# Moving one attention head's neighbour dot product into the spread stage, carried as an extra column of each edge row, with lanes and scores sharing one buffer

A Trainium2 kernel in raw Bass, reviewed for correctness before it was run.

## The reference

~~~python
import numpy as np
import jax
import jax.numpy as jnp
def _softmax(x, axis=-1):
    return jax.nn.softmax(x, axis=axis)
def _gelu(x):
    return jax.nn.gelu(x, approximate=True)
def _silu(x):
    return jax.nn.silu(x)
def _sigmoid(x):
    return jax.nn.sigmoid(x)
def _layernorm(x, axis=-1, eps=1e-05):
    m = jnp.mean(x, axis=axis, keepdims=True)
    v = jnp.var(x, axis=axis, keepdims=True)
    return (x - m) / jnp.sqrt(v + eps)
def _scatter_add(tgt, idx, src, axis=0):
    return tgt.at[idx].add(src)
def _segment_sum(src, seg, n):
    return jax.ops.segment_sum(src, seg, n)
kernel_name = 'mk_gnn_resnorm_d2_gnn_r8_538fb1'
def setup_inputs(seed: int=0):
    np.random.seed(seed)
    _w = jnp.asarray
    def _rec_inputs():
        import jax
        import jax.numpy as jnp
        _gk = jax.random.key(seed)
        x = -0.0005121 + 1.001 * jax.random.normal(jax.random.fold_in(_gk, 1), (6250, 64), jnp.float32)
        _s = jax.random.randint(jax.random.fold_in(_gk, 2), (100000,), 0, 6250, jnp.int32)
        _d = jax.random.randint(jax.random.fold_in(_gk, 3), (100000,), 0, 6250, jnp.int32)
        _loop = jnp.arange(6250, dtype=jnp.int32)
        src = jnp.concatenate([_s, _d, _loop])
        dst = jnp.concatenate([_d, _s, _loop])
        _o = jnp.argsort(dst, stable=True)
        src = src[_o]
        dst = dst[_o]
        edge_attr_64 = -5.3897e-05 + 0.999841 * jax.random.normal(jax.random.fold_in(_gk, 11), (206250, 64), jnp.float32)
        return (x, src, dst, edge_attr_64)
    x, src, dst, edge_attr_64 = _rec_inputs()
    def _L0_gnn_setup():
        import jax, jax.numpy as jnp
        import numpy as np
        N_NODES = 6250
        N_EDGES = 50000
        DIM = 64
        HEADS = 4
        BN_EPS = 1e-05
        def glorot(key, shape, fan_in, fan_out):
            std = np.sqrt(6.0 / (fan_in + fan_out))
            return jax.random.uniform(key, shape, jnp.float32, -std, std)
        def segment_softmax(a, seg, num_segments):
            m = jax.ops.segment_max(a, seg, num_segments=num_segments)
            e = jnp.exp(a - m[seg])
            s = jax.ops.segment_sum(e, seg, num_segments=num_segments)
            return e / (s[seg] + 1e-16)
        key = jax.random.key(seed)
        ks = jax.random.split(key, 6)
        x = jax.random.normal(ks[0], (N_NODES, DIM), jnp.float32)
        edge_attr = jax.random.normal(ks[1], (N_EDGES, DIM), jnp.float32)
        edge_index = jax.random.randint(ks[2], (2, N_EDGES), 0, N_NODES, jnp.int64)
        W = glorot(ks[3], (2 * DIM, HEADS * DIM), 2 * DIM, HEADS * DIM)
        att = glorot(ks[4], (1, HEADS, 2 * DIM), 2 * DIM, 1)
        bias = jnp.zeros((DIM,), jnp.float32)
        bn_gamma = jnp.ones((HEADS,), jnp.float32)
        bn_beta = jnp.zeros((HEADS,), jnp.float32)
        return {'x': x, 'edge_attr': edge_attr, 'W': W, 'att': att, 'bias': bias, 'bn_gamma': bn_gamma, 'bn_beta': bn_beta, 'edge_index': edge_index}
    _L0_gnn_all = _L0_gnn_setup()
    _L0_gnn_in = {k: v for k, v in _L0_gnn_all.items() if k in ('W', 'att', 'bias', 'bn_gamma', 'bn_beta')}
    del _L0_gnn_all
    def _L1_gnn_setup():
        import jax, jax.numpy as jnp
        import numpy as np
        N_NODES = 12500
        def gcn_conv(x, src, dst, W, b):
            n = x.shape[0]
            h = x @ W
            ones = jnp.ones(src.shape[0], dtype=x.dtype)
            deg = jax.ops.segment_sum(ones, dst, num_segments=n)
            dinv = jnp.where(deg > 0, jax.lax.rsqrt(deg), 0.0)
            norm = dinv[src] * dinv[dst]
            msgs = h[src] * norm[:, None]
            out = jax.ops.segment_sum(msgs, dst, num_segments=n)
            return out + b
        key = jax.random.key(seed)
        ks = jax.random.split(key, 4)
        d = 64
        n_edges = 156250
        x = jax.random.normal(ks[0], (N_NODES, d), dtype=jnp.float32)
        edge_index = jax.random.randint(ks[1], (2, n_edges), 0, N_NODES, dtype=jnp.int64)
        W1 = jax.random.normal(ks[2], (d, d), dtype=jnp.float32) / np.sqrt(d)
        b1 = jnp.zeros((d,), dtype=jnp.float32)
        W2 = jax.random.normal(ks[3], (d, d), dtype=jnp.float32) / np.sqrt(d)
        b2 = jnp.zeros((d,), dtype=jnp.float32)
        return {'x': x, 'edge_index': edge_index, 'W1': W1, 'b1': b1, 'W2': W2, 'b2': b2}
    _L1_gnn_all = _L1_gnn_setup()
    _L1_gnn_in = {k: v for k, v in _L1_gnn_all.items() if k in ('W1', 'b1', 'W2', 'b2')}
    del _L1_gnn_all
    return {'x': x, 'src': src, 'dst': dst, 'edge_attr_64': edge_attr_64, 'L0_gnn_W': _L0_gnn_in['W'], 'L0_gnn_att': _L0_gnn_in['att'], 'L0_gnn_bias': _L0_gnn_in['bias'], 'L0_gnn_bn_gamma': _L0_gnn_in['bn_gamma'], 'L0_gnn_bn_beta': _L0_gnn_in['bn_beta'], 'L1_gnn_W1': _L1_gnn_in['W1'], 'L1_gnn_b1': _L1_gnn_in['b1'], 'L1_gnn_W2': _L1_gnn_in['W2'], 'L1_gnn_b2': _L1_gnn_in['b2']}
def reference(x, src, dst, edge_attr_64, L0_gnn_W, L0_gnn_att, L0_gnn_bias, L0_gnn_bn_gamma, L0_gnn_bn_beta, L1_gnn_W1, L1_gnn_b1, L1_gnn_W2, L1_gnn_b2):
    import jax
    import jax.numpy as jnp
    def _L0_gnn_ref(x, edge_attr, W, att, bias, bn_gamma, bn_beta, edge_index):
        import jax, jax.numpy as jnp
        import numpy as np
        N_NODES = 6250
        N_EDGES = 50000
        DIM = 64
        HEADS = 4
        BN_EPS = 1e-05
        def glorot(key, shape, fan_in, fan_out):
            std = np.sqrt(6.0 / (fan_in + fan_out))
            return jax.random.uniform(key, shape, jnp.float32, -std, std)
        def segment_softmax(a, seg, num_segments):
            m = jax.ops.segment_max(a, seg, num_segments=num_segments)
            e = jnp.exp(a - m[seg])
            s = jax.ops.segment_sum(e, seg, num_segments=num_segments)
            return e / (s[seg] + 1e-16)
        act = jax.nn.softplus
        i, j = (edge_index[0], edge_index[1])
        x_i = x[i]
        x_j = x[j]
        out_i = act(jnp.concatenate([x_i, edge_attr], -1) @ W).reshape(-1, HEADS, DIM)
        out_j = act(jnp.concatenate([x_j, edge_attr], -1) @ W).reshape(-1, HEADS, DIM)
        alpha = act((jnp.concatenate([out_i, out_j], -1) * att).sum(-1))
        mu = alpha.mean(0)
        var = alpha.var(0)
        alpha = (alpha - mu) * jax.lax.rsqrt(var + BN_EPS) * bn_gamma + bn_beta
        alpha = act(alpha)
        alpha = segment_softmax(alpha, i, N_NODES)
        msg = out_j * alpha[:, :, None]
        aggr = jax.ops.segment_sum(msg, i, num_segments=N_NODES)
        out = aggr.mean(1) + bias
        return out
    def _L1_gnn_ref(x, edge_index, W1, b1, W2, b2):
        import jax, jax.numpy as jnp
        import numpy as np
        N_NODES = 12500
        def gcn_conv(x, src, dst, W, b):
            n = x.shape[0]
            h = x @ W
            ones = jnp.ones(src.shape[0], dtype=x.dtype)
            deg = jax.ops.segment_sum(ones, dst, num_segments=n)
            dinv = jnp.where(deg > 0, jax.lax.rsqrt(deg), 0.0)
            norm = dinv[src] * dinv[dst]
            msgs = h[src] * norm[:, None]
            out = jax.ops.segment_sum(msgs, dst, num_segments=n)
            return out + b
        n = x.shape[0]
        loop = jnp.arange(n, dtype=edge_index.dtype)
        src = jnp.concatenate([edge_index[0], loop])
        dst = jnp.concatenate([edge_index[1], loop])
        h = gcn_conv(x, src, dst, W1, b1)
        h = gcn_conv(h, src, dst, W2, b2)
        return jax.nn.relu(h)
    edge_index = jnp.stack([src, dst])
    x = _layernorm(x + _L0_gnn_ref(x, edge_attr_64, L0_gnn_W, L0_gnn_att, L0_gnn_bias, L0_gnn_bn_gamma, L0_gnn_bn_beta, edge_index), axis=-1)
    x = _layernorm(x + _L1_gnn_ref(x, edge_index, L1_gnn_W1, L1_gnn_b1, L1_gnn_W2, L1_gnn_b2), axis=-1)
    return x
_drawn_inputs = setup_inputs
def setup_inputs(seed=0):
    import zlib
    import numpy as np
    out = dict(_drawn_inputs(seed))
    spreads = {'L0_gnn_bias': (0.0, 0.1),
     'L0_gnn_bn_gamma': (1.0, 0.6),
     'L0_gnn_bn_beta': (0.0, 0.8),
     'L1_gnn_b1': (0.0, 0.1),
     'L1_gnn_b2': (0.0, 0.1)}
    factors = {}
    for name, (base, spread) in spreads.items():
        noise = np.random.default_rng([zlib.crc32(name.encode()), seed]).standard_normal(out[name].shape)
        drawn = base * np.exp(spread * noise) if base else spread * noise
        out[name] = jnp.asarray(drawn.astype(out[name].dtype))
    for name, factor in factors.items():
        out[name] = (out[name] * factor).astype(out[name].dtype)
    return out
~~~

## The kernel before

This version passed the check below.

Parts that the change does not touch are left out, as marked.

~~~python
import concourse.bass as bass
from concourse import mybir
from contextlib import ExitStack
fp32 = mybir.dt.float32
bf16 = mybir.dt.bfloat16
i32 = mybir.dt.int32
ALU = mybir.AluOpType
ACT = mybir.ActivationFunctionType
AX = mybir.AxisListType
P = 128
D = 64
H = 4
C = H * D
K = 8
UT = 2
BU = 6
PRE = 3
BC = 7
GD = 8
GB = P // GD
GT = 3
REL = 12
WIN = 42
PARTS = 3
EARLY = 2
RW = C + D + 2
NR_BUF = 4
GQ = GB // NR_BUF
CODE = 1024
EXACT = 256
RANGE = 60.0
fp16 = mybir.dt.float16
CAP_SP = 20.0
EXP_CAP = 4.0e8
BN_EPS = 1e-5
LN_EPS = 1e-5
class Sizes:
    def __init__(self, nodes, edges):
# ... lines 39 to 103 left out
def gnn_kernel(nc, x, src, dst, ea, W, att, bias, gamma, beta, W1, b1, W2, b2, out):
    z = Sizes(x.shape[0], src.shape[0])
    NB, HB = z.NB, z.HB
# ... lines 107 to 112 left out
    def sb(ctx, name, shape, dt, side=None):
        return ctx.enter_context(nc.sbuf_tensor(own(name), shape, dt, side=side))
    def ps(ctx, name, shape, dt):
        return ctx.enter_context(nc.psum_tensor(own(name), shape, dt))
    def sem(ctx, name):
# ... lines 118 to 120 left out
        stages[ctx].append(nc.alloc_semaphore(own(name)))
# ... lines 122 to 125 left out
    with top:
        m = {"x_in": x}
        m["rows"] = [nc.dram_tensor(f"rows{h}", (P * n, RW), fp32).ap() for h, n in enumerate(z.TTR)]
        m["rows_d"] = nc.dram_tensor("rows_d", (P * z.TTD, 2), fp32).ap()
        m["ptab"] = nc.dram_tensor("ptab", (HB * P * PARTS, C), bf16).ap()
        m["dlow"] = nc.dram_tensor("dlow", (P, z.NG * K), bf16).ap()
        m["blk"] = nc.dram_tensor("blk", (3, P * z.UC), i32).ap()
        m["pairs"] = nc.dram_tensor("pairs", (z.NG * P * K + GT * P, 2), fp32).ap()
        m["adj"] = nc.dram_tensor("adj", (NB, P, NB * P), bf16).ap()
        m["gtab"] = [nc.dram_tensor(f"gtab{n}", (NB * P, D), fp32).ap() for n in range(2)]
# ... lines 136 to 156 left out
        with ExitStack() as lists:
            m["ioc"] = sb(lists, "ioc", [P, z.GC], fp16)
            m["hi_src"] = sb(lists, "hi_src", [P, z.NG * K], bf16)
            m["ends"] = sb(lists, "ends", [P, z.NG * K, 2], fp32)
            m["dst"] = sb(lists, "dst", [P, z.NG * K], i32)
            m["codes"] = sb(lists, "codes", [P, z.NR], fp32)
            m["wsc"] = sb(lists, "wsc", [P, z.NG], fp32)
            m["lastu"] = sb(lists, "lastu", [1, 2, HB], i32)
            m["startS"] = sb(lists, "startS", [1, z.NR], i32)
            m["fill"] = sb(lists, "fill", [P, UT, RW], fp32)
            key_stage(nc, z, m, sb, ps, sem, x, src, dst)
            table_stage(nc, z, m, sb, ps, sem, W)
            spread_stage(nc, z, m, sb, ps, sem, ea)
        with ExitStack() as edge:
            m["nloA"] = sb(edge, "nloA", [P, z.TT], fp32)
            m["alpha"] = sb(edge, "alpha", [P, H, z.TT], fp32)
            m["top"] = sb(edge, "top", [P, H], fp32)
            half_stage(nc, z, m, sb, ps, sem, att)
            degree_stage(nc, z, m, sb, ps, sem)
            with nc.If(nc.values_load(m["flag"][0:1, 0:1], min_val=0, max_val=1)):
                edge_stage(nc, z, m, sb, ps, sem, att, W)
                tally_stage(nc, z, m, sb, ps, sem)
                sort_stage(nc, z, m, sb, ps, sem)
                degree_stage(nc, z, m, sb, ps, sem)
            m["acc"] = sb(edge, "acc", [P, HB, C + H], fp32)
            m["parts0"] = sb(top, "parts0", [P, NB, PARTS, D], bf16, side="right")
            softmax_stage(nc, z, m, sb, ps, sem, gamma, beta)
            with nc.If(nc.values_load(m["flag"][0:1, 1:2], min_val=0, max_val=1)):
# ... lines 185 to 200 left out
def key_stage(nc, z, m, sb, ps, sem, x, src, dst):
    NB, HB, NG, T = z.NB, z.HB, z.NG, z.NG * K
    with ExitStack() as ctx:
# ... lines 204 to 290 left out
        def _(eng):
            eng.wait_ge(cleared, 4)
            rows = dst[0:rows_flat * T].rearrange("(p t) -> p t", t=T)
            tail = dst[rows_flat * T:z.E].rearrange("(o t) -> o t", o=1)
            eng.dma_start(flat[0:rows_flat, 0:T], rows).then_inc(flat_in, 16)
            eng.dma_start(flat[rows_flat:rows_flat + 1, 0:tail_flat], tail).then_inc(flat_in, 16)
            with nc.allow_non_contiguous_dma(reason="one number of each row"):
                eng.dma_start(flat[0:rows_flat - 1, T:T + 1], rows[1:rows_flat, 0:1]).then_inc(flat_in, 16)
                eng.dma_start(flat[rows_flat - 1:rows_flat, T:T + 1], tail[:, 0:1]).then_inc(flat_in, 16)
            load_keys(eng, key[:, 0, :], src, 0)
# ... lines 301 to 332 left out
        def _(eng):
# ... lines 334 to 337 left out
            eng.iota(m["io50"][:, :], [[1, HB]], base=0, channel_multiplier=0,
                     allow_small_or_imprecise_dtypes=True).then_inc(made, 1)
            eng.iota(m["io128"][:, :], [[1, P]], base=0, channel_multiplier=0,
                     allow_small_or_imprecise_dtypes=True).then_inc(made, 1)
            eng.iota(m["io128b"][:, :], [[1, P]], base=0, channel_multiplier=0,
                     allow_small_or_imprecise_dtypes=True).then_inc(made, 1)
            eng.iota(m["pidx"][:, :], [[1, 1]], base=0, channel_multiplier=1,
                     allow_small_or_imprecise_dtypes=True).then_inc(made, 1)
            eng.iota(uidx[:, :], [[1, z.UC]], base=0, channel_multiplier=z.UC,
                     allow_small_or_imprecise_dtypes=True).then_inc(made, 1)
            eng.iota(m["ioc"][:, :], [[1, z.GC]], base=0, channel_multiplier=0,
                     allow_small_or_imprecise_dtypes=True).then_inc(made, 1)
            eng.iota(m["codes"][:, :], [[CODE, z.NR]], base=0, channel_multiplier=0,
                     allow_small_or_imprecise_dtypes=True).then_inc(made, 1)
            eng.memset(m["onesb"][:, :], 1.0).then_inc(made, 1)
            eng.memset(m["onesf"][:, :], 1.0).then_inc(made, 1)
            eng.memset(blank[:, :, :], 0.0).then_inc(blanked, 1)
            eng.wait_ge(blanked, 1)
# ... lines 356 to 370 left out
        def _(eng):
            eng.wait_ge(made, 9)
            c = Count()
            eng.tensor_scalar(m["ident"][:, :], m["io128"][:, :], m["pidx"][:, 0:1], None,
# ... lines 375 to 435 left out
            eng.scalar_tensor_tensor(m["ends"][:, :, 0], tmp[:, 0, :], -1.0, neg[:, 0, :], ALU.mult,
                                     ALU.subtract).then_inc(v, c.up() and 1)
            eng.tensor_copy(m["ends"][:, :, 1].bitcast(i32), m["dst"][:, :]).then_inc(v, c.up() and 1)
            eng.wait_ge(v, c.n)
            eng.tensor_copy(pair[:, :, 0], m["ends"][:, :, 0]).then_inc(v, c.up() and 1)
            eng.tensor_scalar(tmp[:, 0, :], key[:, 1, :], 3, None, ALU.arith_shift_right).then_inc(v, c.up() and 1)
            eng.tensor_scalar(tmp[:, 1, :], key[:, 1, :], GD - 1, None, ALU.bitwise_and).then_inc(v, c.up() and 1)
# ... lines 443 to 523 left out
        def _(eng):
            eng.wait_ge(made, 9)
            half = z.NR // 2
            for j in range(REL):
# ... lines 528 to 542 left out
def tally_stage(nc, z, m, sb, ps, sem):
    HB, NG = z.HB, z.NG
    with ExitStack() as ctx:
# ... lines 546 to 568 left out
        def _(eng):
            eng.iota(uidx[:, :], [[1, z.UC]], base=0, channel_multiplier=z.UC,
                     allow_small_or_imprecise_dtypes=True).then_inc(made, 1)
        @block.vector
        def _(eng):
# ... lines 574 to 592 left out
            done(eng.tensor_scalar(m["base"][:, 2, :], cnt[:, :], float(P * UT), None, ALU.mult))
            eng.wait_ge(made, 1)
            done(eng.tensor_tensor(cmp[:, :, :], uidx[:, :, None].to_broadcast([P, z.UC, HB]),
                                   incl[:, None, :].to_broadcast([P, z.UC, HB]), ALU.is_ge))
# ... lines 597 to 599 left out
        def _(eng):
            def counts(i, first=False, last=False):
                for j in range(2):
                    eng.wait_ge(oh_ready[j], i + 1)
                    eng.matmul(psc[:, 0:K * HB], m["onesb"][:, :], oh[j][:, :], start=(first and j == 0),
                               stop=(last and j == 1), skip_group_check=True).then_inc(oh_used[j], 1)
            counts(0, first=True)
            with eng.Fori(1, NG // 2 - 1) as i:
                counts(i)
            counts(NG // 2 - 1, last=True)
            eng.wait_ge(oh_used[1], NG // 2)
            eng.sem_inc(counted, 1)
def spread_stage(nc, z, m, sb, ps, sem, ea):
    NB, HB, NG = z.NB, z.HB, z.NG
    PW = PARTS * WIN
    LO = C + D
    with ExitStack() as ctx:
        rows = [sb(ctx, f"rowS{s}", [P, K, RW], fp32) for s in range(NR_BUF)]
        idx = [sb(ctx, f"idx{s}", [P, K], i32) for s in range(NR_BUF)]
        oh = [sb(ctx, f"ohr{j}", [P, K + 1, HB], bf16) for j in range(2)]
        ranks = sb(ctx, "ranks", [P, K, HB], fp32)
        eaS = [sb(ctx, f"eaS{j}", [P, K, D], fp32) for j in range(2)]
        eaT = [sb(ctx, f"eaT{j}", [P, K // 2, P], fp32) for j in range(2)]
        low = [sb(ctx, f"low{j}", [P, K * P], bf16) for j in range(2)]
        ohT = [sb(ctx, f"ohT{j}", [P, P, K], bf16) for j in range(2)]
        win = [sb(ctx, f"win{j}", [P, C], bf16) for j in range(2)]
        lg = [sb(ctx, f"lgS{h}", [P, 2, 2 * C], fp32) for h in range(2)]
        pair = [sb(ctx, f"pairS{q}", [P, GT, 2], fp32) for q in range(GQ)]
        one_s = [sb(ctx, f"one_s{r}", [P, GT, P], bf16) for r in range(2)]
        one_c = [sb(ctx, f"one_c{r}", [P, GT, z.GC], bf16) for r in range(2)]
        cnts = [sb(ctx, f"cnts{u}", [P, NB, GB, GD], bf16) for u in range(2)]
        turned = ps(ctx, "turnedS", [P, K // 2, P], fp32)
        pre = [ps(ctx, f"preS{h}", [P, 2, 2 * C], fp32) for h in range(2)]
        psr = ps(ctx, "psr", [P, 512], fp32)
        psa = [ps(ctx, f"psa{r}", [P, 512], fp32) for r in range(2)]
        cleared, v, begun = sem(ctx, "ohpad"), sem(ctx, "v_spread"), sem(ctx, "scatter_begun")
        ea_in = [sem(ctx, f"ea_in{j}") for j in range(2)]
        ea_kept = sem(ctx, "ea_kept")
        sent = [sem(ctx, f"sent{s}") for s in range(NR_BUF)]
        low_in = [sem(ctx, f"low_in{j}") for j in range(2)]
# ... lines 640 to 656 left out
        low_g = m["dlow"].rearrange("p t -> (p t)").rearrange("(g o e) -> g o e", o=1, e=P * K)
        def step(b, s):
            return NR_BUF * b + s
        def later(b, s, d):
# ... lines 661 to 681 left out
        def _(eng):
# ... lines 683 to 725 left out
                if exists(*two):
                    load_window(*two)
                if more:
                    load_pairs(*near, 2)
                    load_pairs(*near, 3)
            def blocks(b):
                for s in range(NR_BUF):
                    body(b, s)
            def blocks_and_fills(b):
                blocks(b)
                for j in range(each):
                    fill_last(eng, z, m, fill_rows, m["fill"], 1, each * b + j, filled)
            for s in range(2):
                load_ea(0, s)
                load_low(0, s)
                load_window(0, s)
            for q in range(GQ):
                load_pairs(0, 0, q)
            assert each * cut == HB
            rounds(eng, cut, blocks_and_fills)
            rounds(eng, NB, blocks, cut)
            after(eng, body)
        @block.gpsimd
        def _(eng):
            def scatter(b, s, h=1):
                t = step(b, s)
                eng.wait_ge(ea_kept, t + 1)
                eng.wait_ge(idx_ready, t + 1)
                for part in range(2):
                    eng.wait_ge(out_ready[part], t + 1)
                    eng.sem_inc(begun, 1)
                    for k in range(part * K // 2, (part + 1) * K // 2):
                        eng.indirect_dma_start(
                            out=m["rows"][h], out_offset=bass.IndirectOffsetOnAxis(ap=idx[s][:, k:k + 1], axis=0),
                            in_=rows[s][:, k, :], in_offset=None).then_inc(sent[s], 16)
                    if part == 0 and exists(*later(b, s, 1)):
                        eng.wait_ge(pre_ready[0], t + 2)
            def blocks(b, h):
                for s in range(NR_BUF):
                    scatter(b, s, h)
            rounds(eng, cut, lambda b: blocks(b, 0))
            eng.wait_ge(filled, 16 * HB)
# ... lines 768 to 772 left out
        def _(eng):
# ... lines 774 to 786 left out
                wait(eng, pre_ready[1], t - 1)
                eng.tensor_scalar(ohT[j][0:PW, :, :].rearrange("p l k -> p (l k)"), low[j][0:PW, :],
                                  m["wsc"][0:PW, span(t, 1)], None, ALU.is_equal).then_inc(ohT_made, 1)
            def rank(b, s, h, between):
                t = step(b, s)
                j = s % 2
                count = Count()
                def own(ins, k):
                    ins.then_inc(v, count.up() and 1)
                    between(k)
                    eng.wait_ge(v, t * steps + count.n)
                wait(eng, sent[s], b * 16 * K)
                eng.tensor_copy(rows[s][:, :, LO:RW], m["ends"][:, span(t * K, K), :])
                eng.wait_ge(ranked, t + 1)
                own(eng.tensor_tensor(
                    ranks[:, :, :], psr[:, 0:K * HB].rearrange("p (k h) -> p k h", h=HB),
                    m["base"][:, h, None, :].to_broadcast([P, K, HB]), ALU.add), 0)
                if closes(b, s):
                    eng.wait_ge(deg_ready, b)
                    eng.tensor_copy(m["deg"][:, span(b - 1, 1)], psr[:, (K + 1) * HB:(K + 1) * HB + 1])
                eng.tensor_tensor(m["base"][:, h, :], m["base"][:, h, :],
                                  psr[:, K * HB:(K + 1) * HB], ALU.add).then_inc(summed, 1)
                own(eng.tensor_tensor(ranks[:, :, :], ranks[:, :, :], oh[j][:, 0:K, :], ALU.mult), 1)
                assert count.n == steps
                with nc.allow_low_precision(reason="one whole number under 2**24 in each sum"):
# ... lines 812 to 816 left out
                    eng.wait_ge(pair_in[q], (t + 1) * 16)
                    o, c = before(t, q, 2, GQ)
                    wait(eng, built[o], c)
                eng.tensor_scalar(one_c[r][:, k, :], m["ioc"][:, :], m["codes"][:, span(t * GQ + q, 1)],
                                  pair[q][:, k, 1:2], ALU.add, ALU.is_equal)
                ins = eng.tensor_scalar(one_s[r][:, k, :], m["io128b"][:, :], pair[q][:, k, 0:1], 0.0, ALU.add,
                                        ALU.is_equal)
                if k == GT - 1:
                    ins.then_inc(cols_made[q], 1)
            def adj(b, s, q):
                for k in range(GT):
                    column(b, s, q, k)
            def body(b, s, h=1):
                nxt = later(b, s, 1)
                def between(k):
                    if dense(b):
                        column(b, s, 1, k)
                rank(b, s, h, between)
                if dense(b):
                    column(b, s, 1, 2)
                    adj(b, s, 2)
                if exists(*nxt):
                    hots(*nxt)
                    windows(*nxt)
                if dense(b):
                    adj(b, s, 3)
                if dense(nxt[0]):
                    adj(*nxt, 0)
            def blocks(b, h):
                for s in range(NR_BUF):
                    body(b, s, h)
            for j in range(2):
                eng.memset(oh[j][:, K, :], 0.0).then_inc(cleared, 1)
            hots(0, 0)
            windows(0, 0)
            adj(0, 0, 0)
            by_half(eng, blocks)
            after(eng, body)
        @block.scalar
        def _(eng):
            def keep(b, s, q, u):
                t = step(b, s)
                r = q % 2
                if s == 0 and q == 0:
                    if isinstance(b, int):
                        wait(eng, stored[u], b // 2 * 16)
                    else:
                        eng.wait_ge(stored[u], (b - u) * 8)
                    wait(eng, deg_ready, b - 1)
# ... lines 866 to 868 left out
            def softplus(b, s, h):
                t = step(b, s)
                eng.wait_ge(pre_ready[h], t + 1)
                wait(eng, out_ready[h], t)
                eng.activation(lg[h][:, :, :], pre[h][:, :, :], ACT.Exp,
                               accum_out=m["exps"][:, span(2 * t + h, 1)]).then_inc(exp_done[h], 1)
                eng.wait_ge(exp_done[h], t + 1)
                eng.activation(rows[s][:, 4 * h:4 * h + 4, 0:C].rearrange("p (a q) c -> p q a c", q=2),
                               lg[h][:, :, :].rearrange("p q (a c) -> p q a c", c=C), ACT.Ln,
                               bias=1.0).then_inc(out_ready[h], 1)
            def evacuate(b, s):
                t = step(b, s)
# ... lines 881 to 884 left out
                eng.wait_ge(ea_in[s % 2], ea_landed(b, s))
                eng.activation(rows[s][:, :, C:C + D], eaS[s % 2][:, :, :], ACT.Copy).then_inc(ea_kept, 1)
            def body(b, s, u=None):
                nxt = later(b, s, 1)
# ... lines 889 to 896 left out
                if u is not None:
                    keep(b, s, 2, u)
                    keep(b, s, 3, u)
                    if s == NR_BUF - 1:
                        for q in range(GQ):
                            eng.wait_ge(copied[q], step(b, s) + 1)
                        to = m["adj"][b] if isinstance(b, int) else m["adj"][bass.ds(b, 1)].rearrange("o p c -> (o p) c")
                        eng.dma_start(to, cnts[u][:, :, :, :].rearrange("p s g d -> p (s g d)")).then_inc(stored[u], 16)
# ... lines 905 to 1002 left out
def sort_stage(nc, z, m, sb, ps, sem):
    HB, NG, T = z.HB, z.NG, z.NG * K
    n_sort = NG // 2
    with ExitStack() as ctx:
# ... lines 1007 to 1035 left out
        def _(eng):
# ... lines 1037 to 1039 left out
            def scatter(i):
                for j in range(2):
                    eng.wait_ge(idx_ready[j], i + 1)
                    eng.sem_inc(begun, 1)
                    for k in range(K):
                        eng.indirect_dma_start(
                            out=m["rows_d"], out_offset=bass.IndirectOffsetOnAxis(ap=idx[j][:, k:k + 1], axis=0),
                            in_=rows[j][:, k, :], in_offset=None).then_inc(sent[j], 16)
            rounds(eng, n_sort, scatter)
            for j in range(2):
                eng.wait_ge(sent[j], n_sort * 16 * K)
        @block.vector
        def _(eng):
# ... lines 1053 to 1064 left out
            def rank(i, j):
                g = (2 * i + j) * K
                step = Count()
                def own(ins):
                    ins.then_inc(v, step.up() and 1)
                    eng.wait_ge(v, (i * 2 + j) * steps + step.n)
                wait(eng, sent[j], i * 16 * K)
                eng.tensor_copy(rows[j][:, :, 0].bitcast(i32), m["src"][:, span(g, K)])
# ... lines 1073 to 1081 left out
                own(eng.tensor_copy(posi[:, :], posf[:, :]))
                eng.tensor_scalar(lane[:, :], posi[:, :], P - 1, None, ALU.bitwise_and).then_inc(v, step.up() and 1)
                own(eng.tensor_scalar(tile[:, :], posi[:, :], 7, None, ALU.arith_shift_right))
                assert step.n == steps
# ... lines 1086 to 1121 left out
def chunk_transform(nc, z, ctx, sb, ps, sem, m, name, source, w_sb, w_dma, cols, finish, each=None, set_up=None):
# ... lines 1123 to 1185 left out
    def _(eng):
# ... lines 1187 to 1189 left out
        over(eng, chunk)
def fill_last(eng, z, m, rows, fill, h, b, filled):
    u = eng.value_load(m["lastu"][0:1, h, span(b, 1)], min_val=0, max_val=z.NUH[h] + z.HB - 1)
    eng.dma_start(rows[h][:, bass.ds(u, 1), :],
                  fill[:, :, :].rearrange("p (o k) c -> p o (k c)", o=1)).then_inc(filled, 16)
def table_stage(nc, z, m, sb, ps, sem, W):
    NB, HB = z.NB, z.HB
    NP = -(-NB // 2)
    PER, NBITS, NT, NW, NR = 4, 3, 2, 3, 3
# ... lines 1199 to 1309 left out
def half_stage(nc, z, m, sb, ps, sem, att):
    HB, NU = z.HB, z.NU
    n_it = NU // BU
    with ExitStack() as ctx:
# ... lines 1314 to 1325 left out
        pso = [t[:, UT * P:UT * P + UT * P // 2].bitcast(bf16) for t in turned]
        pre = [ps(ctx, f"pre{q}", [P, UT, 2 * C], fp32) for q in range(PRE)]
        def sems(name, n=BU):
            return [sem(ctx, f"{name}{j}") for j in range(n)]
        row_in, ea_kept, one_ready, second_ready, x_turned, o_turned, x_evac, o_evac, pre_ready, exp_done, sp_ready, \
            sp_read = (sems(s) for s in (
                "row_in", "ea_kept", "one_ready", "second_ready", "x_turned", "o_turned", "x_evac", "o_evac",
                "pre_ready", "exp_done", "sp_ready", "sp_read"))
        att_in = sem(ctx, "att_in")
        parts_in = sem(ctx, "parts_in")
        keeping = sem(ctx, "keeping")
        kept = sem(ctx, "sums_kept")
        block = ctx.enter_context(nc.Block())
        rows = [r.rearrange("(u p k) c -> u p k c", p=P, k=UT) for r in m["rows"]]
        def tiles(i, j, h):
            h = int(i >= z.its[0]) if isinstance(i, int) else h
            return rows[h][span((i - h * z.its[0]) * BU + j, 1)].rearrange("o p k c -> (o p) k c")
        def last(i):
            return isinstance(i, int) and i == n_it - 1
        @block.sync
        def _(eng):
            eng.dma_start(P3[:, :, :, :].rearrange("p b n c -> p b (n c)"),
                          m["ptab"].rearrange("(b p n) c -> p b (n c)", p=P, n=PARTS)).then_inc(parts_in, 16)
            for n in range(2):
                eng.dma_start(attb[:, 1 - n, :, :], att[:, :, n * D:(n + 1) * D].to_broadcast([P, H, D]))\
                   .then_inc(att_in, 16)
            def body(i, h):
                for j in range(BU):
                    wait(eng, sp_read[j], i)
                    eng.dma_start(buf[j][:, :, 0, :], tiles(i, j, h)).then_inc(row_in[j], 16)
            paired_parts(eng, z.its, body)
        @block.gpsimd
        def _(eng):
            def body(i, h):
                for j in range(BU):
                    o, c = before(i, j, PRE, BU)
                    eng.wait_ge(row_in[j], (i + 1) * 16)
                    wait(eng, o_turned[o], c)
                    eng.sem_inc(keeping, 1)
                    eng.tensor_scalar(one[j % PRE][:, 1, :], m["io128b"][:, :], buf[j][:, 1, 0, C + D:C + D + 1], 0.0,
                                      ALU.add, ALU.is_equal).then_inc(second_ready[j], 1)
                    eng.tensor_copy(m["nloA"][:, span((i * BU + j) * UT, UT)], buf[j][:, :, 0, C + D])
                    o, c = before(i, j, 2, BU)
                    wait(eng, x_turned[o], c)
                    eng.sem_inc(keeping, 1)
                    eng.tensor_copy(eaC[j % 2][:, :, :], buf[j][:, :, 0, C:C + D]).then_inc(ea_kept[j], 1)
            paired_parts(eng, z.its, body)
        @block.vector
        def _(eng):
            def places(i, j):
                q = j % PRE
                o, c = before(i, j, PRE, BU)
                eng.wait_ge(row_in[j], (i + 1) * 16)
                wait(eng, o_turned[o], c)
                eng.tensor_scalar(one[q][:, 0, :], m["io128b"][:, :], buf[j][:, 0, 0, C + D:C + D + 1], 0.0,
                                  ALU.add, ALU.is_equal).then_inc(one_ready[j], 1)
            def finish(i, j):
                q = j % 2
                o, c = before(i, j, 2, BU)
                eng.wait_ge(sp_ready[j], i + 1)
                wait(eng, sp_read[o], c)
                if j == 0:
                    wait(eng, kept, i)
                for k in range(UT):
                    for h in range(H):
                        n = (j * UT + k) * H + h
                        ins = eng.tensor_tensor_reduce(junk[q][:, k * H + h, :, :],
                                                       buf[j][:, k, :, h * D:(h + 1) * D],
                                                       attb[:, :, h, :], 1.0, 0.0, ALU.mult, ALU.add,
                                                       sums[:, n:n + 1])
                ins.then_inc(sp_read[j], 1)
            def body(i, h):
                for j in range(BU):
                    if not (last(i) and j + PRE >= BU):
                        places(*seg(i, j + PRE, BU))
                    finish(i, j)
                eng.wait_ge(sp_read[BU - 1], i + 1)
                w = BU * UT
                eng.tensor_copy(m["alpha"][:, :, span(i * w, w)],
                                sums[:, :].rearrange("p (t h) -> p h t", h=H)).then_inc(kept, 1)
            eng.wait_ge(att_in, 32)
            for j in range(PRE):
                places(0, j)
            paired_parts(eng, z.its, body)
        @block.scalar
        def _(eng):
            def evacuate(i, j):
                q = j % 2
                o, c = before(i, j, 2, BU)
                wait(eng, pre_ready[o], c)
                eng.wait_ge(x_turned[j], i + 1)
                eng.activation(eaT[q][:, :], psx[q], ACT.Copy).then_inc(x_evac[j], 1)
                eng.activation(oneT[q][:, :], pso[q], ACT.Copy).then_inc(o_evac[j], 1)
            def softplus(i, j):
# ... lines 1420 to 1426 left out
                wait(eng, sp_read[j], i)
                eng.activation(buf[j][:, :, 1, 0:C], lg[q][:, :, :], ACT.Ln, bias=1.0).then_inc(sp_ready[j], 1)
            def body(i, h):
                for j in range(BU):
# ... lines 1431 to 1476 left out
def edge_stage(nc, z, m, sb, ps, sem, att, W):
    HB, NU = z.HB, z.NU
    n_it = NU // BU
    with ExitStack() as ctx:
# ... lines 1481 to 1509 left out
        rows = [r.rearrange("(u p k) c -> u p k c", p=P, k=UT) for r in m["rows"]]
        def tiles(i, j, h):
            h = int(i >= z.its[0]) if isinstance(i, int) else h
            return rows[h][span((i - h * z.its[0]) * BU + j, 1)].rearrange("o p k c -> (o p) k c")
        def last(i):
            return isinstance(i, int) and i == n_it - 1
        @block.sync
        def _(eng):
            eng.dma_start(Wsb[:, :], W).then_inc(parts_in, 16)
            eng.dma_start(P3[:, :, :, :].rearrange("p b n c -> p b (n c)"),
                          m["ptab"].rearrange("(b p n) c -> p b (n c)", p=P, n=PARTS)).then_inc(parts_in, 16)
            for n in range(2):
                eng.dma_start(attb[:, n, :, :], att[:, :, n * D:(n + 1) * D].to_broadcast([P, H, D]))\
                   .then_inc(att_in, 16)
            def load(i, j, h):
                wait(eng, x_turned[j], i)
                wait(eng, lo_kept[j], i)
                eng.dma_start(buf[j][:, :, D:2 * D + 2], tiles(i, j, h)[:, :, C:RW]).then_inc(row_in[j], 16)
            def store(i, j, h):
                q = j % 2
                eng.wait_ge(sp_ready[j], i + 1)
                eng.sem_inc(storing, 1)
                eng.dma_start(tiles(i, j, h)[:, :, 0:C],
                              sp[q][:, :, 1, :, :].rearrange("p k h d -> p k (h d)")).then_inc(stored[j], 16)
            def body(i, h):
                for j in range(BU):
                    store(i, j, h)
                    if not last(i):
                        load(i + 1, j, h)
            for j in range(BU):
# ... lines 1540 to 1544 left out
        def _(eng):
            def gather(i, h):
                for j in range(BU):
                    eng.wait_ge(row_in[j], (i + 1) * 16)
                    eng.sem_inc(begun, 1)
                    for k in range(UT):
                        eng.indirect_dma_start(
                            out=buf[j][:, k, 0:D], out_offset=None, in_=m["x_in"],
                            in_offset=bass.IndirectOffsetOnAxis(
                                ap=buf[j][:, k, 2 * D + 1:2 * D + 2].bitcast(i32), axis=0)).then_inc(got[j], 16)
            paired_parts(eng, z.its, gather)
        @block.vector
        def _(eng):
            def places(i, j):
                q = j % PRE
                o, c = before(i, j, PRE, BU)
                eng.wait_ge(row_in[j], (i + 1) * 16)
                wait(eng, o_turned[o], c)
                eng.tensor_scalar(one[q][:, 0, :], m["io128b"][:, :], buf[j][:, 0, 2 * D:2 * D + 1], 0.0,
                                  ALU.add, ALU.is_equal).then_inc(one_ready[j], 1)
                eng.tensor_copy(m["nloA"][:, span((i * BU + j) * UT, UT)], buf[j][:, :, 2 * D]).then_inc(lo_kept[j], 1)
            def finish(i, j):
                q = j % 2
# ... lines 1568 to 1576 left out
                if j == 0:
                    wait(eng, kept, i)
                for k in range(UT):
                    for h in range(H):
# ... lines 1581 to 1585 left out
            def body(i, h):
# ... lines 1587 to 1592 left out
                eng.tensor_copy(m["alpha"][:, :, span(i * w, w)],
                                sums[:, :].rearrange("p (t h) -> p h t", h=H)).then_inc(kept, 1)
            eng.wait_ge(att_in, 32)
            for j in range(PRE):
# ... lines 1597 to 1599 left out
        def _(eng):
            def places(i, j):
                q = j % PRE
                o, c = before(i, j, PRE, BU)
                eng.wait_ge(row_in[j], (i + 1) * 16)
                wait(eng, o_turned[o], c)
                distances(eng, dist[q], m["io128b"][:, :], lambda k: buf[j][:, 1, 2 * D:2 * D + 1])\
# ... lines 1607 to 1687 left out
def softmax_stage(nc, z, m, sb, ps, sem, gamma, beta):
    TT = z.TT
    A = m["alpha"]
# ... lines 1691 to 1793 left out
def node_max_stage(nc, z, m, sb, ps, sem):
    A = m["alpha"]
    with ExitStack() as ctx:
# ... lines 1797 to 1814 left out
        def _(eng):
            eng.wait_ge(off, z.TT)
        @block.scalar
        def _(eng):
# ... lines 1819 to 1825 left out
        def _(eng):
# ... lines 1827 to 1842 left out
            def take_off(i):
                for k in range(UT):
# ... lines 1845 to 1849 left out
                    eng.tensor_tensor(a, a, psm[:, 0:H], ALU.subtract).then_inc(off, 1)
            eng.tensor_scalar(loA[:, :], m["nloA"][:, :], -1.0, None, ALU.mult).then_inc(lo_ready, 1)
            eng.wait_ge(lo_ready, 1)
            eng.wait_ge(cleared, 1)
            rounds(eng, z.NU, maxima)
            rounds(eng, z.NU, take_off)
            eng.wait_ge(off, z.TT)
            eng.memset(m["top"][:, :], 0.0)
        @block.tensor
# ... lines 1859 to 1877 left out
def weight_stage(nc, z, m, sb, ps, sem, bias):
    A = m["alpha"]
# ... lines 1880 to 1902 left out
def message_stage(nc, z, m, sb, ps, sem):
    n_it = z.NU // BU
    with ExitStack() as ctx:
        oj = [sb(ctx, f"oj{j}", [P, UT, H, D], fp32) for j in range(BU)]
        ND = BU
# ... lines 1908 to 1915 left out
        WEIGHED = (1, 4)
# ... lines 1917 to 1923 left out
        rows = [r.rearrange("(u p k) c -> u p k c", p=P, k=UT) for r in m["rows"]]
        def tiles(i, j, h):
            h = int(i >= z.its[0]) if isinstance(i, int) else h
            return rows[h][span((i - h * z.its[0]) * BU + j, 1)].rearrange("o p k c -> (o p) k c")
# ... lines 1928 to 1930 left out
        def _(eng):
            def load(i, h):
                for j in range(BU):
                    wait(eng, oj_used[j], i)
                    eng.dma_start(oj[j][:, :, :, :].rearrange("p k h d -> p k (h d)"),
                                  tiles(i, j, h)[:, :, 0:C]).then_inc(oj_in[j], 16)
            paired_parts(eng, z.its, load)
        @block.gpsimd
        def _(eng):
            def second(i, h):
                wait(eng, second_ready[BU - 1], i)
                eng.sem_inc(placing, 1)
                eng.tensor_copy(lanes[:, :], m["nloA"][:, span(i * BU * UT, BU * UT)]).then_inc(lanes_kept, 1)
                wait(eng, oj_used[WEIGHED[-1]], i)
                eng.sem_inc(placing, 1)
                eng.tensor_copy(heads[:, :, :], m["alpha"][:, :, span(i * BU * UT, BU * UT)]).then_inc(heads_kept, 1)
                eng.wait_ge(lanes_kept, i + 1)
                eng.wait_ge(heads_kept, i + 1)
# ... lines 1949 to 2012 left out
        def _(eng):
            def sums(i, h):
                for j in range(BU):
                    q = j % ND
# ... lines 2017 to 2054 left out
def node_stage(nc, z, m, sb, ps, sem, w):
    NB, n_it = z.NB, z.NB // BC
    acc, x, parts = m["acc"], m["xn"], m["parts0"]
    PW = (BC // 2) * P
# ... lines 2059 to 2221 left out
def conv_stage(nc, z, m, sb, ps, sem, b1, w, b2, out):
    NB, n_it = z.NB, z.NB // BC
    PW = (BC // 2) * P
    OPEN = 4
# ... lines 2226 to 2473 left out
def gather_stage(nc, z, m, sb, ps, sem, n):
    n_it = z.NUD // BU
    with ExitStack() as ctx:
# ... lines 2477 to 2482 left out
        NS = 2 * BU
# ... lines 2484 to 2566 left out
def close_stage(nc, z, m, sb, ps, sem, n, b, out):
    NB = z.NB
# ... lines 2569 to 2605 left out
_INS = ['x', 'src', 'dst', 'edge_attr_64', 'L0_gnn_W', 'L0_gnn_att', 'L0_gnn_bias', 'L0_gnn_bn_gamma',
        'L0_gnn_bn_beta', 'L1_gnn_W1', 'L1_gnn_b1', 'L1_gnn_W2', 'L1_gnn_b2']
def kernel(**inputs):
# ... lines 2609 to 2614 left out
    for name in _INS:
        a = _np.ascontiguousarray(inputs[name])
        arrays[f"in_{name}_dram"] = a
        args.append(nc.dram_tensor(f"in_{name}_dram", a.shape, _mybir.dt.from_np(a.dtype), kind="ExternalInput").ap())
    shape = inputs['x'].shape
    args.append(nc.dram_tensor("out_0_dram", shape, _mybir.dt.float32, kind="ExternalOutput").ap())
# ... lines 2621 to 2624 left out
~~~

## The change

The vector engine in `half_stage` spends much of its time on attention dot products over both halves of each edge. This version takes head 0's half that depends only on the spread row, computes it in `spread_stage` while the row is still in SBUF, and scatters it with the row in a new column `DOT`. In `half_stage` GpSimd moves the lane number and the ready dot product together into the new buffer `sums_lanes`. The vector engine then needs only the other half for that head and adds the two, so it reads half as many elements for it.

~~~diff
--- before.py
+++ after.py
@@ -22,9 +22,11 @@
 REL = 12
 WIN = 42
 PARTS = 3
 EARLY = 2
-RW = C + D + 2
+DOTS = 1
+DOT = C + D + 2
+RW = DOT + DOTS
 NR_BUF = 4
 GQ = GB // NR_BUF
 CODE = 1024
 EXACT = 256
@@ -165,12 +167,13 @@
             m["startS"] = sb(lists, "startS", [1, z.NR], i32)
             m["fill"] = sb(lists, "fill", [P, UT, RW], fp32)
             key_stage(nc, z, m, sb, ps, sem, x, src, dst)
             table_stage(nc, z, m, sb, ps, sem, W)
-            spread_stage(nc, z, m, sb, ps, sem, ea)
+            spread_stage(nc, z, m, sb, ps, sem, ea, att)
         with ExitStack() as edge:
-            m["nloA"] = sb(edge, "nloA", [P, z.TT], fp32)
-            m["alpha"] = sb(edge, "alpha", [P, H, z.TT], fp32)
+            m["sums"] = sb(edge, "sums_lanes", [P, H + 1, z.TT], fp32)
+            m["nloA"] = m["sums"][:, 0, :]
+            m["alpha"] = m["sums"][:, 1:H + 1, :]
             m["top"] = sb(edge, "top", [P, H], fp32)
             half_stage(nc, z, m, sb, ps, sem, att)
             degree_stage(nc, z, m, sb, ps, sem)
             with nc.If(nc.values_load(m["flag"][0:1, 0:1], min_val=0, max_val=1)):
@@ -608,9 +611,9 @@
                 counts(i)
             counts(NG // 2 - 1, last=True)
             eng.wait_ge(oh_used[1], NG // 2)
             eng.sem_inc(counted, 1)
-def spread_stage(nc, z, m, sb, ps, sem, ea):
+def spread_stage(nc, z, m, sb, ps, sem, ea, att):
     NB, HB, NG = z.NB, z.HB, z.NG
     PW = PARTS * WIN
     LO = C + D
     with ExitStack() as ctx:
@@ -623,8 +626,12 @@
         low = [sb(ctx, f"low{j}", [P, K * P], bf16) for j in range(2)]
         ohT = [sb(ctx, f"ohT{j}", [P, P, K], bf16) for j in range(2)]
         win = [sb(ctx, f"win{j}", [P, C], bf16) for j in range(2)]
         lg = [sb(ctx, f"lgS{h}", [P, 2, 2 * C], fp32) for h in range(2)]
+        att_row = sb(ctx, "att_row", [P, H, D], fp32)
+        weighed = sb(ctx, "weighed", [P, K, DOTS, D], bf16)
+        att_row_in = sem(ctx, "att_row_in")
+        dotted = [sem(ctx, f"dotted{h}") for h in range(2)]
         pair = [sb(ctx, f"pairS{q}", [P, GT, 2], fp32) for q in range(GQ)]
         one_s = [sb(ctx, f"one_s{r}", [P, GT, P], bf16) for r in range(2)]
         one_c = [sb(ctx, f"one_c{r}", [P, GT, z.GC], bf16) for r in range(2)]
         cnts = [sb(ctx, f"cnts{u}", [P, NB, GB, GD], bf16) for u in range(2)]
@@ -734,8 +741,9 @@
             def blocks_and_fills(b):
                 blocks(b)
                 for j in range(each):
                     fill_last(eng, z, m, fill_rows, m["fill"], 1, each * b + j, filled)
+            eng.dma_start(att_row[:, :, :], att[:, :, D:2 * D].to_broadcast([P, H, D])).then_inc(att_row_in, 16)
             for s in range(2):
                 load_ea(0, s)
                 load_low(0, s)
                 load_window(0, s)
@@ -751,9 +759,9 @@
                 t = step(b, s)
                 eng.wait_ge(ea_kept, t + 1)
                 eng.wait_ge(idx_ready, t + 1)
                 for part in range(2):
-                    eng.wait_ge(out_ready[part], t + 1)
+                    eng.wait_ge(dotted[part], t + 1)
                     eng.sem_inc(begun, 1)
                     for k in range(part * K // 2, (part + 1) * K // 2):
                         eng.indirect_dma_start(
                             out=m["rows"][h], out_offset=bass.IndirectOffsetOnAxis(ap=idx[s][:, k:k + 1], axis=0),
@@ -795,9 +803,9 @@
                     ins.then_inc(v, count.up() and 1)
                     between(k)
                     eng.wait_ge(v, t * steps + count.n)
                 wait(eng, sent[s], b * 16 * K)
-                eng.tensor_copy(rows[s][:, :, LO:RW], m["ends"][:, span(t * K, K), :])
+                eng.tensor_copy(rows[s][:, :, LO:DOT], m["ends"][:, span(t * K, K), :])
                 eng.wait_ge(ranked, t + 1)
                 own(eng.tensor_tensor(
                     ranks[:, :, :], psr[:, 0:K * HB].rearrange("p (k h) -> p k h", h=HB),
                     m["base"][:, h, None, :].to_broadcast([P, K, HB]), ALU.add), 0)
@@ -825,8 +833,17 @@
                     ins.then_inc(cols_made[q], 1)
             def adj(b, s, q):
                 for k in range(GT):
                     column(b, s, q, k)
+            def dots(b, s, part):
+                t = step(b, s)
+                eng.wait_ge(out_ready[part], t + 1)
+                for k in range(part * K // 2, (part + 1) * K // 2):
+                    for n in range(DOTS):
+                        ins = eng.tensor_tensor_reduce(weighed[:, k, n, :], rows[s][:, k, n * D:(n + 1) * D],
+                                                       att_row[:, n, :], 1.0, 0.0, ALU.mult, ALU.add,
+                                                       rows[s][:, k, DOT + n:DOT + n + 1])
+                ins.then_inc(dotted[part], 1)
             def body(b, s, h=1):
                 nxt = later(b, s, 1)
                 def between(k):
                     if dense(b):
@@ -839,18 +856,21 @@
                     hots(*nxt)
                     windows(*nxt)
                 if dense(b):
                     adj(b, s, 3)
+                dots(b, s, 0)
                 if dense(nxt[0]):
                     adj(*nxt, 0)
+                dots(b, s, 1)
             def blocks(b, h):
                 for s in range(NR_BUF):
                     body(b, s, h)
             for j in range(2):
                 eng.memset(oh[j][:, K, :], 0.0).then_inc(cleared, 1)
             hots(0, 0)
             windows(0, 0)
             adj(0, 0, 0)
+            eng.wait_ge(att_row_in, 16)
             by_half(eng, blocks)
             after(eng, body)
         @block.scalar
         def _(eng):
@@ -1334,8 +1354,9 @@
         att_in = sem(ctx, "att_in")
         parts_in = sem(ctx, "parts_in")
         keeping = sem(ctx, "keeping")
         kept = sem(ctx, "sums_kept")
+        begun_sums = sem(ctx, "sums_begun")
         block = ctx.enter_context(nc.Block())
         rows = [r.rearrange("(u p k) c -> u p k c", p=P, k=UT) for r in m["rows"]]
         def tiles(i, j, h):
             h = int(i >= z.its[0]) if isinstance(i, int) else h
@@ -1363,9 +1384,11 @@
                     wait(eng, o_turned[o], c)
                     eng.sem_inc(keeping, 1)
                     eng.tensor_scalar(one[j % PRE][:, 1, :], m["io128b"][:, :], buf[j][:, 1, 0, C + D:C + D + 1], 0.0,
                                       ALU.add, ALU.is_equal).then_inc(second_ready[j], 1)
-                    eng.tensor_copy(m["nloA"][:, span((i * BU + j) * UT, UT)], buf[j][:, :, 0, C + D])
+                    eng.tensor_copy(m["sums"][:, 0:1 + DOTS, span((i * BU + j) * UT, UT)],
+                                    buf[j][:, :, 0, C + D:DOT + 1:2].rearrange("p k n -> p n k"))\
+                       .then_inc(begun_sums, 1)
                     o, c = before(i, j, 2, BU)
                     wait(eng, x_turned[o], c)
                     eng.sem_inc(keeping, 1)
                     eng.tensor_copy(eaC[j % 2][:, :, :], buf[j][:, :, 0, C:C + D]).then_inc(ea_kept[j], 1)
@@ -1388,22 +1411,31 @@
                     wait(eng, kept, i)
                 for k in range(UT):
                     for h in range(H):
                         n = (j * UT + k) * H + h
-                        ins = eng.tensor_tensor_reduce(junk[q][:, k * H + h, :, :],
-                                                       buf[j][:, k, :, h * D:(h + 1) * D],
-                                                       attb[:, :, h, :], 1.0, 0.0, ALU.mult, ALU.add,
-                                                       sums[:, n:n + 1])
+                        if h < DOTS:
+                            ins = eng.tensor_tensor_reduce(junk[q][:, k * H + h, 0, :],
+                                                           buf[j][:, k, 1, h * D:(h + 1) * D],
+                                                           attb[:, 1, h, :], 1.0, 0.0, ALU.mult, ALU.add,
+                                                           sums[:, n:n + 1])
+                        else:
+                            ins = eng.tensor_tensor_reduce(junk[q][:, k * H + h, :, :],
+                                                           buf[j][:, k, :, h * D:(h + 1) * D],
+                                                           attb[:, :, h, :], 1.0, 0.0, ALU.mult, ALU.add,
+                                                           sums[:, n:n + 1])
                 ins.then_inc(sp_read[j], 1)
             def body(i, h):
                 for j in range(BU):
                     if not (last(i) and j + PRE >= BU):
                         places(*seg(i, j + PRE, BU))
                     finish(i, j)
                 eng.wait_ge(sp_read[BU - 1], i + 1)
                 w = BU * UT
-                eng.tensor_copy(m["alpha"][:, :, span(i * w, w)],
-                                sums[:, :].rearrange("p (t h) -> p h t", h=H)).then_inc(kept, 1)
+                made = sums[:, :].rearrange("p (t h) -> p h t", h=H)
+                eng.tensor_copy(m["alpha"][:, DOTS:H, span(i * w, w)], made[:, DOTS:H, :])
+                eng.wait_ge(begun_sums, (i + 1) * BU)
+                eng.tensor_tensor(m["alpha"][:, 0:DOTS, span(i * w, w)], m["alpha"][:, 0:DOTS, span(i * w, w)],
+                                  made[:, 0:DOTS, :], ALU.add).then_inc(kept, 1)
             eng.wait_ge(att_in, 32)
             for j in range(PRE):
                 places(0, j)
             paired_parts(eng, z.its, body)
@@ -1523,9 +1555,9 @@
                    .then_inc(att_in, 16)
             def load(i, j, h):
                 wait(eng, x_turned[j], i)
                 wait(eng, lo_kept[j], i)
-                eng.dma_start(buf[j][:, :, D:2 * D + 2], tiles(i, j, h)[:, :, C:RW]).then_inc(row_in[j], 16)
+                eng.dma_start(buf[j][:, :, D:2 * D + 2], tiles(i, j, h)[:, :, C:DOT]).then_inc(row_in[j], 16)
             def store(i, j, h):
                 q = j % 2
                 eng.wait_ge(sp_ready[j], i + 1)
                 eng.sem_inc(storing, 1)
~~~

## The check

The check is the build for the chip, then a run in the instruction-level simulator with its race detector on. The run must end, and the outputs must be finite and agree with the reference within bounds. The ways it can end:

A. it passes
B. a data race: two accesses to the same memory (SBUF, PSUM or DRAM) that nothing orders, a PSUM bank conflict among them
C. a semaphore race: a wait that different increments can meet, or an increment or clear that is not ordered with a wait and can change what the wait sees
D. deadlock or hang: instructions wait on each other for ever, whether the build finds the cycle, the simulator stops, or the run times out
E. NaN or inf turns up in an output or on the way
F. wrong values: finite, but they differ from the reference by more than the check allows
G. a read of memory that was never written or still holds another tile's data, or an access out of bounds
H. the build refuses the kernel: no space, an operand or instruction that the hardware rules do not allow, or a check of the builder such as low-precision accumulation
I. the chip stops the program with an error

## The review, before the run

**Spread stage, `rows[s]` column `DOT`.** Vector writes it in `dots`; GpSimd's scatter reads it.
- The scatter now has `eng.wait_ge(dotted[part], t + 1)`. `dots` first waits `out_ready[part]` for t + 1, so ScalarE's Ln output stays ordered before the scatter through vector.
- `dotted[part]` rises once per step, on the last of four reduces. VectorE is a strict FIFO, so that covers the earlier three.
- Reuse four steps later: `rank` waits `sent[s]` for `b * 16 * K` before any new write. `sent` can reach that only after scatters that waited for `dotted`. ScalarE's next Ln must already come after those scatters, so it also comes after the `dots` reads.
- The part 1 reduces touch rows 4–7 while the part 0 scatter reads rows 0–3. The bytes are disjoint.

**`weighed`.** This scratch has one copy, rewritten every step. Between two uses, `rank` waits on `v`, raised by vector instructions later than the previous `dots`. Write after write is therefore ordered.

**`att_row`.** One DMA, waited with `att_row_in` ≥ 16 before `by_half`. It holds `att[:, :, D:2 * D]`, the half that `half_stage` keeps in `attb[:, 0]` beside the loaded row.

**Deadlock in the spread stage.** Vector now blocks on Ln of its own step.
- At `dots(b, s, 0)` it has already issued this step's adjacency columns 1–3, the rank update, and the next step's `hots` and `windows`. Column 0 came one step earlier.
- `adj(*nxt, 0)` comes before `dots(b, s, 1)`.
- ScalarE's `keep` for q = 2 and 3 ends its body, so the visible order does not make Ln of step t need columns 1–3 of step t + 1.
- GpSimd's `pre_ready[0]` ≥ t + 2 needs the next windows, which precede both `dots`. No cycle shows, though TensorE's order is hidden.
- The tail runs the same `body` through `after`, so `dotted` counts every step.

**Half stage, `m["sums"]`.** GpSimd writes planes 0 and 1, vector writes planes 2–4, then adds into plane 1.
- `begun_sums` rises once per (i, j), six per trip. Vector waits `(i + 1) * BU` before the in-place add.
- GpSimd's copy follows its `second_ready` instruction with no wait between, and vector has already waited for `sp_read[BU - 1]`, which depends on that one-hot. The new wait cannot hang.
- `kept` is on the add, after the plain copy, and guards reuse of the local `sums`.
- `buf[j]` is reloaded after `sp_read[j]`, which goes back through `ea_kept[j]`, issued after GpSimd's copy.

**Indices.** C + D = 320, DOT = 322, RW = 323. The slice `C + D:DOT + 1:2` picks 320 and 322, two elements. Turned to `p n k` it is [P, 2, 2], like the destination. `edge_stage` takes `C:DOT`, 66 wide, into `D:2 * D + 2`, also 66. `ends` is 2 wide and goes to `LO:DOT`.

**Arithmetic.** For head 0, `half_stage` takes `buf[j][:, k, 1, ...]` with `attb[:, 1, h, :]`, which is `att[0:D]`. The spread dot supplies the other half, so the sum is the reference's. Elementwise products go to bf16 `weighed`, but the accumulator column is fp32.

**Views.** `m["nloA"]` and `m["alpha"]` are now slices, not tensors. Dim 0 still steps one whole row. Planes 1–4 are contiguous, so merging h and t remains possible.

**Space.** The spread stage gains 1 KiB for `att_row`, 1 KiB for `weighed` and 128 B of row buffers per partition. `half_stage` gains about 100 B. Lanes and scores keep their total size. Four semaphores are added over two stages.

**Least trusted place.** `m["fill"]` is now 323 wide and its initialisation in `table_stage` is not shown. If that code named its columns one by one, column 322 of padding rows would be unwritten. A whole-tile memset followed by a lane value is far likelier. Next come the builder's treatment of a bf16 elementwise output in `tensor_tensor_reduce` and of a stepped slice of odd extent.

A 0.81, B 0.04, C 0.01, D 0.03, E 0.02, F 0.03, G 0.02, H 0.04, I 0.00

Forecast: A.

## The result

The version passed the check. It also gave the right result on a Trainium2 chip.

## Which parts matter

Each of these was run through the same check:

- the change without its part at lines 829 to 853 (from `def body(b, s, h=1):`) of the kernel before: deadlocked ("DeadlockException: Deadlock detected! / simulate(): machine quiescent with 11 timeline(s) still parked — deadlock: /   core 0 I-40989: parked on SemWait { wait: SyncWait { sync_type: semaphore, id: 108, ant_name: Some("ea_kept"), wait_mode: sem_ge_reg, wait_value: None, wait_reg: Some("SP_tmp_2295") }, receive_overhead_ns: 0 }")
- the change without its part at lines 1392 to 1527 (from `ins = eng.tensor_tensor_reduce(junk[q][:, k * H + h, :, :],`) of the kernel before: was refused by the build ("AssertionError: in_.size() = 17152, out.size() = 16896 in_.shape = (128, 2, 67), out.shape = (128, 2, 66) /   line 180, in gnn_kernel: edge_stage(nc, z, m, sb, ps, sem, att, W) /   line 1539, in edge_stage: @block.sync")

## Why

**Scatter against the new column.** GpSimd's scatter reads whole rows of `rows[s]`, and column `DOT` is now written by the vector engine. `eng.wait_ge(dotted[part], t + 1)` stands before the indirect DMAs, and `ins.then_inc(dotted[part], 1)` stands on the last of the four reduces of a part. `dots` itself first waits `eng.wait_ge(out_ready[part], t + 1)`, so ScalarE's Ln output also comes before the scatter. Each part signals once per step.

The first run with a part left out removes `dots` and its calls but keeps GpSimd's wait. In code order the waiter is GpSimd's `dotted` wait, ahead of its DMAs. The holder should be the increment in vector's `dots`, which that version lacks. Nothing else shown raises `dotted`, so the first scatter never issues.

The printed parked timeline waits on `ea_kept` with an SP register. It is most likely a later victim: `ea_kept` is raised by ScalarE's copy into `rows[s]`, whose reuse depends on the scatter. The other ten timelines are not named, so that chain is read from the code.

**Vector waiting on its own step.** In the full change `dots(b, s, 0)` comes after `rank`, after columns 1 to 3 and after the next step's `hots` and `windows`. GpSimd's `eng.wait_ge(pre_ready[0], t + 2)` needs those next windows, which are already issued. The pass shows that no cycle closes. Other placements of `dots` were not run.

**Row buffer reuse.** Each step issues eight DMAs of 16, and `wait(eng, sent[s], b * 16 * K)` asks for 128 per earlier block. It comes before the new writes to columns `LO:DOT` and `DOT`. Those DMAs waited on `dotted`, so they also follow the `dots` reads.

**Shared buffer in `half_stage`.** GpSimd writes planes 0 and 1, and vector copies planes 2 to 4. Vector then adds into plane 1 after `eng.wait_ge(begun_sums, (i + 1) * BU)`, with six increments a trip. Without that wait, the order of the add after GpSimd's copy would rest on the chain from GpSimd's later `ea_kept[j]` instruction to `sp_ready[j]`, part of which is left out above (not run). `kept` is on the add, which follows the plain copy, so the local `sums` is not rewritten early.

**Same-engine read of `sums`.** The Trainium skill page "VectorE: DVE Perf Modes" says that program order alone does not make a Vector read after a Vector write safe. `eng.wait_ge(sp_read[BU - 1], i + 1)` stands before both reads of `made`.

**Widths.** C + D is 320, `DOT` is 322 and `RW` is 323. `edge_stage` must take `C:DOT`, which is 66 wide. The second run left `C:RW` there and the build refused 67 against 66. That run also dropped the split reduces and the add, but the build stopped first, so it decides nothing about them. Leaving `LO:RW` in `rank` would be 3 wide against 2 in `ends` (not run).

**Values.** Spread rows use `att[:, :, D:2 * D]`. `half_stage` uses plane 1 with `attb[:, 1, h, :]`, which is `att[0:D]`. The two halves are complementary, and results agreed within bounds.

**Not settled.** Whatever fills column 322 of `m["fill"]` is not shown above. No run isolates the bf16 `weighed` output.

## On a chip

A simulator pass alone is no run on the chip; the skill page on VectorE measures on trn2 a stale Vector read of a reduction's result just written when no semaphore is between. The code waits on `sp_read[BU - 1]` and `begun_sums` before its reads, and the reported run on a Trainium2 chip gave the right result. Nothing shown tells how many chip runs were made.

## The review in hindsight

The forecast was right. The deciding step was following `dotted` from `out_ready` through the four reduces to the scatter, once per step, and finding that `adj(*nxt, 0)` and the next windows precede the last wait. The first run with a part left out confirms that the kernel hangs when that signal is missing.

The count of 66 in `edge_stage` was also correct, and the second run shows the build rejecting 67.

The place named as least trusted, the extra column of `m["fill"]`, caused no failure. The review said that its initialisation lies in lines left out. Its belief in a whole-tile memset is still unproved, though the outputs were finite and correct. No real flaw in the argument shows.

## What to carry to other kernels

When a row gains a column, follow every slice that ended at the old width: the leftover `C:RW` was enough for the build to refuse the kernel. When a new producer is put between two engines, move the consumer's wait to the new signal, check that the producer itself waits on the old signal, and check that it raises the new one on every step, because the run without the producer deadlocked. The engine left parked in a deadlock message need not be the one that waits on the missing signal. On VectorE, keep a semaphore wait between a reduce's accumulator output and the next instruction that reads it.
